# A change to a kernel

A Trainium2 kernel in raw Bass. Each change is traced through the code before it is run; then its result is given, and at the end why.

## The inputs

The reference program's inputs, by name, type and shape:

~~~text
x: float32 [128, 32, 512]
cond_512: float32 [128, 64]
L0_cond_weights: float32 [4, 32, 32, 3]
L0_cond_biases: float32 [4, 32]
L0_cond_mod_w: float32 [4, 32, 64]
L0_cond_mod_b: float32 [4, 32]
L0_ffn_w_gate_up: float32 [2752, 512]
L0_ffn_w_down: float32 [512, 1376]
L1_cond_weights: float32 [4, 32, 32, 3]
L1_cond_biases: float32 [4, 32]
L1_cond_mod_w: float32 [4, 32, 64]
L1_cond_mod_b: float32 [4, 32]
L1_ffn_up: float32 [16, 32, 128]
L1_ffn_down: float32 [16, 128, 32]
L1_ffn_perm: int32 [512]
~~~

## The kernel

This version passes the check below. Parts that the changes do not touch are left out, as marked.

~~~python
from contextlib import ExitStack
import numpy as np
import concourse.bass as bass
from concourse import mybir
F32 = mybir.dt.float32
F32R = mybir.dt.float32r
I32 = mybir.dt.int32
ALU = mybir.AluOpType
ACT = mybir.ActivationFunctionType
BATCH, CH, LEN = 128, 32, 512
P = 128
J = 4
NBLK = LEN // J
STYLE = 64
KT = 3
# ... lines 16 to 19 left out
TB = 16
TOK = TB * CH
TURNS = BATCH // TB
GB = 4
GROUPS = BATCH // GB
SUBS = TB // GB
HB = TB // 2
HN = HB * CH
INNER = NBLK - 2
TQ, TL, TU = 5, 7, 9
WINDOWS = 3 * J
FF = 1376
FCH = [(c, min(P, FF - c)) for c in range(0, FF, P)]
NF = len(FCH)
HEADS, HM = 16, 128
HPQ = P // CH
SEG = 3
# ... lines 37 to 39 left out
def compose_coefficients():
    kb = np.convolve(np.array(BLUR), np.array(BLUR)) * 2.0
# ... lines 42 to 49 left out
class Sems:
    def __init__(self, ctx, nc, L):
        def sem(name):
            return ctx.enter_context(nc.semaphore(f"{name}_{L}"))
# ... lines 54 to 62 left out
        self.piece_in = [sem(f"piece_in{i}") for i in range(4)]
# ... lines 64 to 66 left out
        self.rows_in = sem("rows_in")
        self.a4_in = sem("a4_in")
        self.res_in = [sem(f"res_in{s}") for s in range(SUBS)]
        self.out_done = [sem(f"out_done{s}") for s in range(SUBS)]
        self.e_in = [sem(f"e_in{hh}") for hh in range(2)]
        self.conv_ready = sem("conv_ready")
# ... lines 73 to 75 left out
        self.lifted = sem("lifted")
        self.kept = sem("kept")
        self.first_ready = sem("first_ready")
        self.act_done = sem("act_done")
# ... lines 80 to 85 stand in the diff
            self.hid_ready = sem("hid_ready")
            self.down_done = sem("down_done")
            self.ends_kept = sem("ends_kept")
        else:
            self.gathers = sem("gathers")
            self.onehot = sem("onehot")
            self.perm_ready = sem("perm_ready")
            self.t_high = sem("t_high")
            self.t_ready = sem("t_ready")
# ... lines 95 to 101 stand in the diff
STEP_LIFT = 36
STEP_STYLED = 47
class NetSteps:
    def __init__(self, g0, groups, vec_before, net_before):
# ... lines 106 to 109 left out
        self.before = vec_before
# ... lines 111 to 124 left out
def build(nc, d, out):
    x1_dram = nc.dram_tensor("x1_scratch", [BATCH, CH, J, NBLK], F32, kind="Internal").ap()
    x_of = [d["x0"], x1_dram]
    y_of = [x1_dram, out]
    a4_dram = [nc.dram_tensor(f"a4_rows_{L}", [BATCH, CH], F32, kind="Internal").ap() for L in range(2)]
    edge_dram = [nc.dram_tensor(f"edge_rows_{L}", [2 * SEG, J, GROUPS, GB, CH], F32, kind="Internal").ap()
                 for L in range(2)]
    MM = nc.tensor.matmul
    V = nc.vector
    with ExitStack() as top:
        def sb(name, shape, dt=F32, c=top):
            return c.enter_context(nc.sbuf_tensor(name, shape, dt))
        bank = [top.enter_context(nc.psum_tensor(f"bank{i}", [P, 512], F32)) for i in range(8)]
# ... lines 138 to 143 stand in the diff
        tg = sb("tg", [P, NTAB, GROUPS])
        bt = sb("bt", [P, 3, GROUPS])
        modb = sb("modb", [P, LAYERS])
        bias = sb("bias", [P, LAYERS])
# ... lines 148 to 158 left out
        with ExitStack() as place:
            before_rows = sb("before_rows", [P, SUBS * 512], F32, place)
        rows = sb("rows", [2 * SEG, SUBS, 512], F32R)
        pick = sb("pick", [2 * SEG, P], F32R)
        with ExitStack() as place:
            sb("before_e", [P, (2 * J + 1) * TOK - 2 * SEG * P], F32, place)
            mid_e = sb("mid_e", [P, 2 * SEG * P], F32R, place)
        taps_e = sb("taps_e", [P, WINDOWS, TOK])
        xin = sb("xin", [P, TB, NBLK])
        a4 = sb("a4", [KT * CH, TOK])
# ... lines 169 to 175 left out
        middle = taps_e[:, J - 1:2 * J + 1, :].rearrange("p w n -> p (w n)")
        fb = middle[:, 0:2048]
        pick_raw = a4[0:2 * SEG, 0:P]
# ... lines 179 to 196 left out
        def load_styles(sp, L):
            S = sems[L]
            for dst, src in ((cond, d["cond"]), (modw, d["modw"][L]), (wio, d["wio"][L]),
                             (modb[:], d["modb"][L])):
                sp.dma_start(dst, src).then_inc(S.style_in, 16)
        def load_lifts(sp, L):
            S = sems[L]
            for dst, src in ((w2r[:], d["w2r"][L]), (coef[:], d["coef"]), (w4[:], d["w4"][L]),
                             (bias[:], d["bias"][L]), (ident[:], d["ident"]), (lift1[:], d["lift1"][L]),
                             (lift3a[:], d["lift3a"][L]), (lift3b, d["lift3b"][L])):
                sp.dma_start(dst, src).then_inc(S.lift_in, 16)
        N_STYLE, N_LIFT = 4, 8
        def load_a4(q, L, t):
            q.dma_start(a4[:], a4_dram[L].rearrange("b o -> (b o)")[bass.ds(t * TOK, TOK)]
                        .partition_broadcast(KT * CH)).then_inc(sems[L].a4_in, 16)
        def spread(sp, L, hh):
            for g in range(J):
                tiles = 3 if g == 0 else 2
                for j in range(J):
                    sp.dma_start(taps_e[CH * j:CH * (j + 1), g + j:g + j + J * (tiles - 1) + 1:J,
                                        hh * HN:(hh + 1) * HN],
                                 h3[CH * g:CH * (g + 1), 0:tiles, :]).then_inc(sems[L].e_in[hh], 16)
        def style_products(pe, L, b):
            pe.wait_ge(sems[L].style_in, 16 * N_STYLE)
            for l in range(LAYERS):
                last = MM(b[:, l * BATCH:(l + 1) * BATCH], modw[:, l, :], cond, start=True, stop=True)
            last.then_inc(sems[L].prods, 1)
        def style_sums(pe, L, b):
            pe.wait_ge(sems[L].vec, STEP_SQ)
            for l in range(LAYERS):
                last = MM(b[:, l * BATCH:(l + 1) * BATCH], wsq[:, l, :, :].rearrange("p r o -> p (r o)"),
                          sq[:, l, :], start=True, stop=True)
            last.then_inc(sems[L].prods, 1)
# ... lines 230 to 291 left out
        def step(pe, L, t, n, banks):
# ... lines 293 to 295 left out
            if n > 0:
                pe.wait_ge(S.kept, STEPS * t + n)
            if st == 0:
                pe.wait_ge(S.seed, 4 * t + 2 * (hh + 1))
                MM(a[:, 0:HN], lift1[:, 0:P], r0, start=True, stop=True)
                last = MM(a[0:CH, HN:2 * HN], lift1[:, P:P + CH], r0, start=True, stop=True)
            if st == 1:
                la, lb = (x.rearrange("p a b -> p (a b)") for x in (lift2a[:], lift2b))
                for c0, m, at in ((0, P, 0), (P, 3 * CH, HN)):
                    MM(a[0:m, at:at + HN], la[:, c0:c0 + m], h1a[:], start=True, stop=False)
                    last = MM(a[0:m, at:at + HN], lb[:, c0:c0 + m], h1b, start=False, stop=True)
            if st == 2:
# ... lines 308 to 310 left out
                last = MM(b[0:CH, 0:HN], lift3a[:, 2 * P:2 * P + CH], h2a[:], start=True, stop=True)
            last.then_inc(S.lifted, 1)
# ... lines 313 to 320 left out
        def keep(dve, L, t, n, banks):
# ... lines 322 to 324 left out
            dve.wait_ge(S.lifted, STEPS * t + n + 1)
# ... lines 326 to 330 left out
            for dst, src, at, m in tiles:
                f = tab[0:m, (A2, A1, A0)[st], bass.ds(t * TB + hh * HB, HB)].unsqueeze(2).to_broadcast([m, HB, CH])
                last = V.tensor_tensor(dst.rearrange("p (b o) -> p b o", b=HB),
                                       src[0:m, at:at + HN].rearrange("p (b o) -> p b o", b=HB), f, ALU.mult)
            last.then_inc(S.kept, 1)
            if n == 0:
                first_matrix(dve, L, t, 1)
        def net_tiles(steps, one, two, ta, bd, e, banks, net_in):
            G = steps.groups
# ... lines 340 to 348 left out
        def net_products(pe, L, T, stage):
            S = sems[L]
            bd, at = T["bd"], T["steps"]
            G = at.groups
            banks = T["banks"][stage]
            def taps(dst, l, ks, moving):
                for n, (k, src) in enumerate(zip(ks, moving)):
                    last = MM(dst, bd[:, l * KT + k, :], src, start=(n == 0), stop=(n == len(ks) - 1))
                last.then_inc(S.net, 1)
# ... lines 358 to 361 left out
            if stage == 1:
                pe.wait_ge(S.net_in, T["net_in"])
# ... lines 364 to 375 left out
            if stage == 4:
                pe.wait_ge(S.vec, at.vb)
                dst = banks[0][:, 0:SEG * G * J].rearrange("p (s g j) -> p g s j", s=SEG, j=J)
                taps(dst, 3, range(KT), [T["nvb"][:, :, :, k:k + 7:2] for k in range(KT)])
            if stage == 5:
                pe.wait_ge(S.vec, at.o)
                for s in range(SEG):
                    last = nc.tensor.transpose(banks[0][0:G * J, s * P:(s + 1) * P],
                                               T["ta"][:, s * G * J:(s + 1) * G * J], ident[:])
                last.then_inc(S.net, 1)
        def net_values(dve, L, T, link, stage):
            S = sems[L]
            at = T["steps"]
            G = at.groups
            own = slice(at.g0, at.g0 + G)
            banks = T["banks"].get(stage)
            def evacuate(b, dst, g0, gn, n, fa_, fb_):
                src = b[:, 0:gn * SEG * n].rearrange("p (g s n) -> p g s n", g=gn, s=SEG)
# ... lines 394 to 407 left out
            if stage == 0:
# ... lines 409 to 411 left out
                else:
                    dve.wait_ge(sems[0].ends_kept, at.g0 + G)
# ... lines 414 to 425 left out
            if stage == 2:
                for c, (g0, gn) in enumerate(at.one_chunks):
# ... lines 428 to 430 left out
                    evacuate(banks[2 * c + 1], ny[:, g0:g0 + gn, :, 1:17:2], g0, gn, 8, A2, 1)
# ... lines 432 to 438 left out
            if stage == 3:
                for c, (g0, gn) in enumerate(at.v_chunks):
                    dve.wait_ge(S.net, at.p3 + c + 1)
                    evacuate(banks[c], nv[:, g0:g0 + gn, :, :], g0, gn, NV, A3, 2)
# ... lines 443 to 447 left out
            if stage == 4:
                dve.wait_ge(S.net, at.p4 + 1)
                src = banks[0][:, 0:SEG * G * J].rearrange("p (s g j) -> p s g j", s=SEG, j=J)
                d3 = tg[:, D3, own].unsqueeze(1).unsqueeze(3).to_broadcast([P, SEG, G, J])
                link(V.tensor_tensor(no, src, d3, ALU.mult))
                link(V.tensor_scalar(no, no, bias[:, 3:4], None, ALU.add))
                link.at(at.o)
            if stage == 5:
                dve.wait_ge(S.net, at.p5 + 1)
                src = banks[0][0:G * J, 0:SEG * P].rearrange("p (s n) -> p s n", s=SEG)
                link(V.tensor_copy(T["e"][:, 0], src))
                link(V.tensor_tensor(T["e"][:, 1], src, T["e"][:, 0].bitcast(F32), ALU.subtract))
                link.at(at.edge)
        def net_left(pe, L, T, stage):
            at = T["steps"]
            pe.wait_ge(sems[L].vec, (at.x, at.one, at.y, at.v, at.o, at.edge)[stage])
        def store_edges(sp, L, T, stored):
            at = T["steps"]
            sp.wait_ge(sems[L].vec, at.edge)
            G = at.groups
            for j in range(J):
                sp.dma_start(edge_dram[L][:, j, at.g0:at.g0 + G, :, :].rearrange("r g b o -> g r (b o)"),
                             T["e"][j * G:(j + 1) * G].rearrange("p r s n -> p (r s) n").bitcast(F32)
                             ).then_inc(sems[L].edge_out, 16)
            sp.wait_ge(sems[L].edge_out, 16 * J * stored)
        def load_x(sp, L, t):
            for j in range(J):
                sp.dma_start(xin[CH * j:CH * (j + 1), :, :],
                             x_of[L][bass.ds(t * TB, TB), :, j, :].rearrange("b c n -> c b n")
                             ).then_inc(sems[L].x_in, 16)
        def load_rows(sp, L, t):
            for j in range(J):
                sp.dma_start(rows[:].bitcast(F32).rearrange("r g (b j o) -> r (g b) j o", b=GB, j=J)[:, :, j, :],
                             edge_dram[L][:, j, bass.ds(t * SUBS, SUBS), :, :].rearrange("r g b o -> r (g b) o")
                             ).then_inc(sems[L].rows_in, 16)
        def load_res(sp, L, t, s, res):
            NR = res.shape[1]
            x_rows = x_of[L].rearrange("b c j n -> (b c) (j n)")
            sp.dma_start(res[:, s % NR, :], x_rows[bass.ds(t * TOK + s * P, P), :]).then_inc(sems[L].res_in[s % NR], 16)
        def store_out(sp, L, t, s, res):
            NR = res.shape[1]
            y_rows = y_of[L].rearrange("b c j n -> (b c) (j n)")
            sp.wait_ge(sems[L].out_ready, SUBS * t + s + 1 + OUT0)
            sp.dma_start(y_rows[bass.ds(t * TOK + s * P, P), :], res[:, s % NR, :]).then_inc(sems[L].out_done[s % NR], 16)
        def reload_res(sp, L, t, s, res):
            NR = res.shape[1]
            if L == 0:
                sp.wait_ge(sems[L].ends_kept, SUBS * t + s + 1)
            sp.wait_ge(sems[L].out_done[s % NR], 16 * (SUBS // NR * t + s // NR + 1))
            load_res(sp, L, *((t, s + NR) if s + NR < SUBS else (t + 1, s + NR - SUBS)), res)
        def sync_turn(sp, L, t, res, edges=None):
            S = sems[L]
            NR = res.shape[1]
            sp.wait_ge(S.conv_ready, SUBS * t + SUBS)
            load_x(sp, L, t + 1)
            load_rows(sp, L, t + 1)
            for hh in range(2):
                sp.wait_ge(S.kept, STEPS * t + STEPS + 3 * (hh + 1))
                spread(sp, L, hh)
            if edges is not None:
                store_edges(sp, L, edges, 2)
# ... lines 509 to 530 stand in the diff
            return MM(dst, w_lo, m_hi, start=False, stop=final)
        def z_view(z, g):
            return z[:, :, P * g:P * (g + 1)].rearrange("p j (b o) -> p b j o", b=GB)
        def z_bank(g):
            return bank[g][:, :].rearrange("p (b j o) -> p b j o", b=GB, j=J)
        def z_high_parts(act, L, t, z_hi):
            for g in range(SUBS):
                act.wait_ge(sems[L].conv_ready, SUBS * t + g + 1)
                nc.scalar.activation(z_view(z_hi, g), z_bank(g), ACT.Copy).then_inc(sems[L].z_high, 1)
        def z_low_parts(dve, L, t, z_hi, z_lo):
            for g in range(SUBS):
# ... lines 542 to 556 stand in the diff
            dn_lo = sb("dn_lo", [P, NF, LEN], F32R, ctx)
            hid = sb("hid", [P, 2, TOK], F32, ctx)
            res = sb("res0", [P, 2, TOK], F32, ctx)
            with ExitStack() as pre:
                wide = GROUPS * SEG
                two, ta, bd = (sb(f"net_{n}_0", [P, w], F32, pre)[:] for n, w in
                               (("two", wide * NZ), ("ta", wide * NZ), ("bd", LAYERS * KT * P)))
                e = sb("net_e_0", [P, 2 * SEG * P], F32R, pre)[:]
# ... lines 565 to 575 stand in the diff
            pieces += [(d["dn"][i0:i0 + m, :], dn_hi[0:m, i, :], dn_lo[0:m, i, :])
                       for i, (i0, m) in enumerate(FCH)]
            def pair(c):
                return bank[2 * (c % 2)], bank[2 * (c % 2) + 1]
# ... lines 580 to 583 left out
            NT = (GROUPS // 2) * SEG
# ... lines 585 to 592 left out
            with nc.Block() as block:
                @block.sync
                def _(sp):
                    load_styles(sp, 0)
                    sp.dma_start(pick_raw, d["pick"]).then_inc(pick_in, 16)
                    load_lifts(sp, 0)
                    sp.dma_start(xe1[:], d["xe0"]).then_inc(S.net_in, 16)
                    sp.dma_start(T["bd"], d["bd"][0]).then_inc(S.net_in, 16)
# ... lines 601 to 607 left out
                    sp.wait_ge(zeroed, 2)
                    for hh in range(2):
                        sp.wait_ge(S.kept, 3 * (hh + 1))
                        spread(sp, 0, hh)
                    store_edges(sp, 0, T, 1)
                    load_rows(sp, 0, 0)
                    sp.wait_ge(S.piece_lo, len(pieces))
                    for s in range(2):
                        load_res(sp, 0, 0, s, res)
                    with sp.Fori(0, TURNS - 1) as t:
                        sync_turn(sp, 0, t, res)
                    t = TURNS - 1
                    sp.wait_ge(S.conv_ready, SUBS * TURNS)
                    load_styles(sp, 1)
                    load_lifts(sp, 1)
                    sp.dma_start(T1["bd"], d["bd"][1]).then_inc(N.net_in, 16)
                    sp.wait_ge(N.vec, STEP_A4)
                    sp.dma_start(a4_dram[1], a4t[:]).then_inc(N.a4_out, 16)
                    sp.wait_ge(N.a4_out, 16)
                    load_a4(sp, 1, 0)
                    load_x(sp, 1, 0)
                    store_edges(sp, 1, T1, 1)
# ... lines 630 to 657 stand in the diff
                        i0, m = FCH[c]
                        if c >= 2:
                            pe.wait_ge(S.mul_done, NF * t + c - 1)
                        for which, ready in ((0, S.first_ready), (1, S.second_ready)):
                            if which == 1 and between is not None:
                                between()
                            col = which * FF + i0
                            dst = pair(c)[which][0:m, :]
                            for j in range(J):
                                last = three(dst, gu_hi[:, j, col:col + m], gu_lo[:, j, col:col + m],
                                             z_hi[:, j, :], z_lo[:, j, :], j == 0, j == J - 1)
                            last.then_inc(ready, 1)
                    def down(t, c):
                        i0, m = FCH[c]
                        pe.wait_ge(S.hid_ready, NF * t + c + 1)
                        for s in range(SUBS):
                            hi = hid_hi[0:m, c % 2, P * s:P * (s + 1)]
                            lo = hid_lo[0:m, c % 2, P * s:P * (s + 1)]
                            last = three(bank[4 + s][:, :], hi, lo, dn_hi[0:m, c, :], dn_lo[0:m, c, :],
                                         c == 0, c == NF - 1)
                            if c == NF - 1:
                                last.then_inc(S.acc_ready, 1)
                        if c < NF - 1:
                            last.then_inc(S.down_done, 1)
                    def bridge(t, c, place):
                        kind, n = BRIDGE.get(c, {}).get(place, (None, 0))
                        if kind is not None:
                            pe.wait_ge(S.mul_done, NF * t + c)
# ... lines 686 to 691 left out
                    def bridge_left(c):
                        for kind, n in BRIDGE.get(c, {}).values():
                            if kind == "style":
                                pe.wait_ge(N.vec, (STEP_SQ, STEP_SUMS, STEP_A4)[n])
                            if kind == "net":
                                net_left(pe, 1, T1, n)
# ... lines 698 to 704 stand in the diff
                        pe.wait_ge(S.z_ready, SUBS * t + SUBS)
                        for c in range(NF):
                            if more and 2 <= c <= STEPS:
                                pe.wait_ge(S.kept, STEPS * t + STEPS + c)
                            if not more:
# ... lines 710 to 714 left out
                            if c >= 1:
                                pe.wait_ge(S.mul_done, NF * t + c)
                            if more and 1 <= c < STEPS:
                                step(pe, 0, t + 1, c, other)
                            if not more:
                                bridge(t, c, 1)
                            if c == 1 and more:
                                pe.wait_ge(S.kept, STEPS * t + STEPS + 1)
# ... lines 723 to 728 stand in the diff
                    first = (bank[4], bank[5])
                    step(pe, 0, 0, 0, first)
                    step(pe, 0, 0, 1, first)
                    net_products(pe, 0, T, 1)
                    step(pe, 0, 0, 2, first)
                    step(pe, 0, 0, 3, first)
                    net_products(pe, 0, T, 2)
                    step(pe, 0, 0, 4, first)
                    step(pe, 0, 0, 5, first)
# ... lines 738 to 744 stand in the diff
                        turn(t, True)
                    turn(TURNS - 1, False)
                @block.scalar
# ... lines 748 to 762 stand in the diff
                            load_piece(i + 3)
                    def turn(t, more):
                        if more:
                            act.wait_ge(S.seed, 4 * t + 4)
                            load_a4(act, 0, t + 1)
                        z_high_parts(act, 0, t, z_hi)
                        for c in range(NF):
                            m = FCH[c][1]
                            act.wait_ge(S.first_ready, NF * t + c + 1)
                            if c >= 2:
                                act.wait_ge(S.hid_ready, NF * t + c - 1)
                            nc.scalar.activation(hid[0:m, c % 2, :], pair(c)[0][0:m, :], ACT.Silu).then_inc(S.act_done, 1)
                            if not more and c == 2:
                                style_root(act, 1)
# ... lines 777 to 782 stand in the diff
                    style_factors_1(dve, 0, link, bank[0])
                    style_factors_2(dve, 0, link, bank[1])
                    style_factors_3(dve, 0, link, bank[2])
                    first = (bank[4], bank[5])
                    dve.engine_nop().then_inc(S.out_ready, OUT0)
# ... lines 788 to 790 left out
                    net_values(dve, 0, T, link, 0)
                    keep(dve, 0, 0, 1, first)
                    net_values(dve, 0, T, link, 1)
# ... lines 794 to 796 left out
                    net_values(dve, 0, T, link, 2)
                    keep(dve, 0, 0, 5, first)
                    for n in range(3, 6):
                        net_values(dve, 0, T, link, n)
                    next_link = Link(dve, N.vec)
                    def bridge(c, place):
                        kind, n = BRIDGE.get(c, {}).get(place, (None, 0))
# ... lines 804 to 815 left out
                    def hidden(t, c, m):
                        k = c % 2
                        if c >= 2:
                            dve.wait_ge(S.down_done, (NF - 1) * t + c - 1)
                        V.tensor_copy(hid_hi[0:m, k, :], hid[0:m, k, :]).then_inc(S.high_done, 1)
                        dve.wait_ge(S.high_done, NF * t + c + 1)
                        V.tensor_tensor(hid_lo[0:m, k, :], hid[0:m, k, :], hid_hi[0:m, k, :].bitcast(F32),
                                        ALU.subtract).then_inc(S.hid_ready, 1)
                    def turn(t, more):
                        if more:
                            first_matrix(dve, 0, t + 1, 0)
                        z_low_parts(dve, 0, t, z_hi, z_lo)
                        if more:
                            keep(dve, 0, t + 1, 0, (bank[4], bank[5]))
                        for c in range(NF):
                            m = FCH[c][1]
                            if not more:
                                bridge(c, 0)
                            dve.wait_ge(S.act_done, NF * t + c + 1)
                            dve.wait_ge(S.second_ready, NF * t + c + 1)
                            V.tensor_tensor(hid[0:m, c % 2, :], hid[0:m, c % 2, :], pair(c)[1][0:m, :],
                                            ALU.mult).then_inc(S.mul_done, 1)
                            dve.wait_ge(S.mul_done, NF * t + c + 1)
                            hidden(t, c, m)
                            other = pair(c + 1)
                            if more and 1 <= c < STEPS:
# ... lines 842 to 865 stand in the diff
                                (("one", wide * NY), ("two", wide * NZ), ("ta", wide * NZ), ("bd", LAYERS * KT * P)))
            e = sb("net_e_1", [GROUPS // 2 * J, 2 * SEG * P], F32R, ctx)[:]
            z_hi = sb("z_hi_1", [P, J, TOK], F32R, ctx)
            z_lo = sb("z_lo_1", [P, J, TOK], F32R, ctx)
            NH = 2 * HPQ
            STEP_AT = {1: 1, 3: 2, 5: 3, 7: 4, 9: 5}
            hid = sb("hid1", [P, NH, TOK], F32, ctx)
            tp = sb("tp", [P, 2, 2, TOK], F32R, ctx)
            y_hi = sb("y_hi", [P, J, TOK], F32R, ctx)
            y_lo = sb("y_lo", [P, J, TOK], F32R, ctx)
            cbanks = (bank[6], bank[7])
            T2 = net_tiles(NetSteps(GROUPS // 2, GROUPS // 2, T1["steps"].edge, T1["steps"].p_end),
                           one, two, ta, bd, e, {1: cbanks[0:1], 2: cbanks, 3: cbanks, 4: cbanks[0:1],
                                                 5: cbanks[1:2]}, 32)
            NET_AT = {10: 1, 11: 2, 13: 3, 15: 4, 16: 5}
            obanks = (bank[0], bank[1], bank[6], bank[7])
# ... lines 882 to 891 stand in the diff
                    with sp.Fori(1, TURNS - 1) as t:
                        sync_turn(sp, 1, t, res)
                    for s in range(SUBS):
                        store_out(sp, 1, TURNS - 1, s, res)
                    for s in range(SUBS):
                        sp.wait_ge(S.out_done[s], 16 * TURNS)
                @block.gpsimd
                def _(pool):
                    G = nc.gpsimd
                    for i in range(4):
                        h = slice(4 * i, 4 * i + 4)
                        pool.wait_ge(S.piece_hi, i + 1)
                        G.tensor_tensor(up_lo[:, h, :], stage[:, h, :], up_hi[:, h, :].bitcast(F32),
                                        ALU.subtract).then_inc(S.piece_lo, 1)
                    pool.wait_ge(S.piece_in[1], 16 * 4)
                    G.tensor_copy(pcol[:], pcol_i[:]).then_inc(S.onehot, 1)
                    pool.wait_ge(S.onehot, 1)
                    for j in range(J):
                        G.tensor_scalar(scatter[:, j, :], posrow[:], pcol[:, j:j + 1], None, ALU.is_equal).then_inc(S.onehot, 1)
                @block.tensor
                def _(pe):
                    def permute(t, q):
                        if q >= 2:
                            pe.wait_ge(S.t_ready, J * t + q - 1)
                        dst = bank[q % 2][:, :]
                        for j in range(J):
                            w = gather[:, j, P * q:P * (q + 1)]
                            MM(dst, w, z_hi[:, j, :], start=(j == 0), stop=False)
                            last = MM(dst, w, z_lo[:, j, :], start=False, stop=(j == J - 1))
                        last.then_inc(S.perm_ready, 1)
                    def head_up(t, h):
# ... lines 923 to 925 left out
                        if h >= 2:
                            pe.wait_ge(S.act_done, HEADS * t + h - 1)
                        pair = h % HPQ // 2
                        own = slice(64 * pair, 64 * pair + 64)
                        MM(bank[2 + h % 2][:, :], up_hi[:, h, :], tp[:, q % 2, pair, :], start=True, stop=False)
                        MM(bank[2 + h % 2][:, :], up_lo[own, h, :], tp[own, q % 2, pair, :],
                           start=False, stop=True).then_inc(S.first_ready, 1)
                    def heads_down(t, q):
                        pe.wait_ge(S.act_done, HEADS * t + HPQ * (q + 1))
                        if q >= 2:
                            pe.wait_ge(S.y_ready, J * t + q - 1)
                        for r in range(HPQ):
                            h = HPQ * q + r
                            last = MM(bank[4 + q % 2][CH * r:CH * (r + 1), :], hd[:, h, :], hid[:, h % NH, :],
# ... lines 940 to 947 stand in the diff
                        pe.wait_ge(S.z_ready, SUBS * t + SUBS)
                        if first:
                            pe.wait_ge(S.gathers, 1 + J)
                        permute(t, 0)
                        permute(t, 1)
                        if first:
                            pe.wait_ge(S.piece_lo, 4)
                            pe.wait_ge(S.piece_in[2], 16)
                        for h in range(HEADS + 2):
                            if h < HEADS:
# ... lines 958 to 960 left out
                            if more and h in STEP_AT:
                                step(pe, 1, t + 1, STEP_AT[h], cbanks)
                            if first and h in NET_AT:
                                if NET_AT[h] == 1:
                                    pe.wait_ge(S.kept, 2 * STEPS)
                                else:
                                    net_left(pe, 1, T2, NET_AT[h] - 1)
# ... lines 968 to 970 left out
                        if more:
                            pe.wait_ge(S.kept, STEPS * t + 2 * STEPS)
                        if first:
                            net_left(pe, 1, T2, 5)
                            pe.wait_ge(S.onehot, 1 + J)
                        for qs in (range(J - 1), range(J - 1, J)):
                            for s in range(SUBS):
                                for q in qs:
                                    if s == 0:
                                        pe.wait_ge(S.y_ready, J * t + q + 1)
                                    MM(obanks[s][:, :], y_hi[:, q, P * s:P * (s + 1)], scatter[:, q, :],
                                       start=(q == 0), stop=False)
                                    last = MM(obanks[s][:, :], y_lo[:, q, P * s:P * (s + 1)], scatter[:, q, :],
# ... lines 984 to 989 stand in the diff
                    turn(TURNS - 1, False)
                def t_tail(t, q, act=None, dve=None):
                    if act is not None:
                        act.wait_ge(S.perm_ready, J * t + q + 1)
                        if q >= 2:
                            act.wait_ge(S.first_ready, HEADS * t + HPQ * (q - 1))
                        for pair in range(2):
                            own = slice(64 * pair, 64 * pair + 64)
                            nc.scalar.activation(tp[own, q % 2, pair, :], bank[q % 2][own, :], ACT.Copy).then_inc(S.t_high, 1)
                    else:
                        for pair in range(2):
                            own = slice(64 * pair, 64 * pair + 64)
                            rest = slice(64 - 64 * pair, P - 64 * pair)
                            dve.wait_ge(S.t_high, 2 * J * t + 2 * q + pair + 1)
                            last = V.tensor_tensor(tp[rest, q % 2, pair, :], bank[q % 2][own, :],
                                                   tp[own, q % 2, pair, :].bitcast(F32), ALU.subtract)
# ... lines 1006 to 1016 stand in the diff
                        h = slice(4 * i, 4 * i + 4)
                        nc.scalar.activation(up_hi[:, h, :], stage[:, h, :], ACT.Copy).then_inc(S.piece_hi, 1)
                    def turn(t, more):
                        if more:
# ... lines 1021 to 1025 left out
                        for h in range(HEADS + 2):
                            if h < HEADS:
                                act.wait_ge(S.first_ready, HEADS * t + h + 1)
                                if h >= NH:
                                    act.wait_ge(S.sum_ready, J * t + h // HPQ - 1)
                                nc.scalar.activation(hid[:, h % NH, :], bank[2 + h % 2][:, :], ACT.Gelu).then_inc(S.act_done, 1)
                            if h % 4 == 2 and 2 + h // 4 < J:
                                t_tail(t, 2 + h // 4, act=act)
                            if h >= 5 and h % 4 == 1:
                                q = (h - 5) // 4
                                act.wait_ge(S.sum_ready, J * t + q + 1)
                                nc.scalar.activation(y_hi[:, q, :], bank[4 + q % 2][:, :], ACT.Copy).then_inc(S.y_high, 1)
                    with act.Fori(0, TURNS - 1) as t:
                        turn(t, True)
                    turn(TURNS - 1, False)
                @block.vector
                def _(dve):
                    link = Link(dve, S.vec)
                    link.done = T1["steps"].edge
                    dve.engine_nop().then_inc(S.out_ready, OUT0)
                    dve.wait_ge(S.piece_in[1], 16 * 4)
                    V.tensor_copy(prow[:], prow_i[:]).then_inc(S.gathers, 1)
                    dve.wait_ge(S.gathers, 1)
                    for j in range(J):
                        V.tensor_scalar(gather[:, j, :], prow[:], poscol[:, j:j + 1], None, ALU.is_equal).then_inc(S.gathers, 1)
                    def turn(t, more, first=False):
                        if more:
                            first_matrix(dve, 1, t + 1, 0)
                        z_low_parts(dve, 1, t, z_hi, z_lo)
                        if more:
# ... lines 1056 to 1058 left out
                        for h in range(HEADS + 2):
                            if more and h in STEP_AT:
# ... lines 1061 to 1067 left out
                            if h >= 5 and h % 4 == 1:
                                q = (h - 5) // 4
                                dve.wait_ge(S.y_high, J * t + q + 1)
                                V.tensor_tensor(y_lo[:, q, :], bank[4 + q % 2][:, :], y_hi[:, q, :].bitcast(F32),
                                                ALU.subtract).then_inc(S.y_ready, 1)
                        add_residual(dve, 1, t, res, obanks)
                    turn(0, True, True)
                    with dve.Fori(1, TURNS - 1) as t:
                        turn(t, True)
                    turn(TURNS - 1, False)
def layouts(x, cond_512, w, perm, L1_ffn_up, L1_ffn_down, L0_ffn_w_gate_up, L0_ffn_w_down):
    f = np.float32
    a = {}
    a["x0"] = x.reshape(BATCH, CH, NBLK, J).transpose(0, 1, 3, 2)
    ends = np.stack([x[:, :, 0:2 * J], x[:, :, LEN - 2 * J:]], 2)
    a["xe0"] = ends.reshape(GROUPS, GB * CH, 2, 2 * J).transpose(1, 0, 2, 3)
    a["cond"] = cond_512.T
    per = {k: [] for k in ("modw", "modb", "bias", "wio", "bd", "lift1", "w2r", "lift3a", "lift3b", "w4")}
    for weights, biases, mod_w, mod_b in w:
        per["modw"].append(np.tile(mod_w.transpose(2, 0, 1), (1, 1, J)))
        per["modb"].append(np.tile(mod_b.T, (J, 1)))
        per["bias"].append(np.tile(biases.T, (GB, 1)))
        per["wio"].append(weights.transpose(2, 0, 3, 1))
        bd = np.zeros((P, LAYERS * KT, P), f)
        for l in range(LAYERS):
            for k in range(KT):
                m = weights[l, :, :, k] if l == 1 else weights[l, :, :, k].T
# ... lines 1095 to 1120 left out
    pick = np.zeros((2, SEG, P), f)
# ... lines 1122 to 1131 left out
    up = np.zeros((HPQ, CH, HEADS, HM), f)
# ... lines 1133 to 1163 left out
~~~

## The check

Each version is built for the chip and then run in the instruction-level simulator with its race detector on. The run must end, and the outputs must be finite and agree with the reference within bounds. A version can fail by a data race, a semaphore race, a deadlock, NaN or inf, wrong values, a read of memory that it has not written, or a refusal by the build. The simulator fills memory that was never written with NaN and refuses most reads of bytes that still belong to an earlier tile. The race detector takes semaphore waits and drains, with what follows from them, as order. Queue order serves between TensorE's matmuls and transposes, except in the row-tile case below; on another engine it does not order a compute instruction's write after an earlier compute instruction's read, whatever the distance. It also counts as data races, when nothing orders them, two engines on one PSUM bank and 32-partition quadrant, reads included; two matmuls from different row tiles of one tiling mode into one bank and quadrant; and two Pool instructions in which different Q7 cores both read or both write the same 16 partitions, the cores being counted from each operand's start partition. A wait on an engine's compute instruction covers its earlier compute instructions. Most reads of SBUF or PSUM bytes last written under another tensor's name are refused, padding included.

## Change 1, to the kernel above

~~~diff
--- before.py
+++ after.py
@@ -80,6 +80,7 @@
         self.acc_ready = sem("acc_ready")
         self.out_ready = sem("out_ready")
         if L == 0:
+            self.res_end_in = sem("res_end_in")
             self.second_ready = sem("second_ready")
             self.mul_done = sem("mul_done")
             self.high_done = sem("high_done")
@@ -95,7 +96,7 @@
             self.sum_ready = sem("sum_ready")
             self.y_high = sem("y_high")
             self.y_ready = sem("y_ready")
-OUT0 = 3
+OUT0 = 1
 E_DMAS = J * J
 STEPS = 6
 STEP_SQ, STEP_SUMS, STEP_TAB, STEP_A4 = 11, 12, 25, 26
@@ -138,6 +139,7 @@
         sems = [Sems(top, nc, L) for L in range(2)]
         zeroed = top.enter_context(nc.semaphore("zeroed"))
         pick_in = top.enter_context(nc.semaphore("pick_in"))
+        zeros_ready = top.enter_context(nc.semaphore("zeros_ready"))
         pick_ready = top.enter_context(nc.semaphore("pick_ready"))
         xe1 = sb("xe1", [P, GROUPS, 2, 2 * J])
         tab = sb("tab", [P, A3 + 1, BATCH])
@@ -509,22 +511,29 @@
             for s in range(SUBS):
                 store_out(sp, L, t, s, res)
                 reload_res(sp, L, t, s, res)
-        def convolve(pe, L, t):
+        def convolve(pe, L, t, zero_rows=None):
             S = sems[L]
             pe.wait_ge(S.x_in, 16 * J * t + 16 * J)
-            pe.wait_ge(S.rows_in, 16 * J * t + 16 * J)
+            if zero_rows is None:
+                pe.wait_ge(S.rows_in, 16 * J * t + 16 * J)
             for g in range(SUBS):
                 if g % 2 == 0:
                     pe.wait_ge(S.e_in[g // 2], 16 * E_DMAS * t + 16 * E_DMAS)
-                MM(bank[g][:, :], pick[:], rows[:, g, :], start=True, stop=False)
+                MM(bank[g][:, :], pick[:], rows[:, g, :] if zero_rows is None else zero_rows,
+                   start=True, stop=False)
                 for bb in range(GB):
                     b = GB * g + bb
                     dst = bank[g][0:INNER, P * bb:P * (bb + 1)].rearrange("p (j o) -> p j o", j=J)
                     for s in (-1, 0, 1):
                         last = MM(dst, xin[:, b, 1 + s:1 + s + INNER],
                                   taps_e[:, J * (1 - s):J * (2 - s), CH * b:CH * (b + 1)],
-                                  start=False, stop=(bb == GB - 1 and s == 1))
-                last.then_inc(S.conv_ready, 1)
+                                  start=False, stop=(bb == GB - 1 and s == 1 and zero_rows is None))
+                if zero_rows is None:
+                    last.then_inc(S.conv_ready, 1)
+            if zero_rows is not None:
+                pe.wait_ge(S.rows_in, 16 * J * t + 16 * J)
+                for g in range(SUBS):
+                    MM(bank[g][:, :], pick[:], rows[:, g, :], start=False, stop=True).then_inc(S.conv_ready, 1)
         def three(dst, w_hi, w_lo, m_hi, m_lo, first, final):
             MM(dst, w_hi, m_hi, start=first, stop=False)
             MM(dst, w_hi, m_lo, start=False, stop=False)
@@ -542,15 +551,33 @@
                 dve.wait_ge(sems[L].z_high, SUBS * t + g + 1)
                 V.tensor_tensor(z_view(z_lo, g), z_bank(g), z_view(z_hi, g).bitcast(F32),
                                 ALU.subtract).then_inc(sems[L].z_ready, 1)
-        def add_residual(dve, L, t, res, banks):
+        def add_residual(dve, L, t, res, banks, end=None):
             S = sems[L]
             NR = res.shape[1]
             for s in range(SUBS):
                 dve.wait_ge(S.acc_ready, SUBS * t + s + 1)
+                if end is not None and s >= 2:
+                    dve.wait_ge(S.res_end_in, 16)
+                    V.tensor_tensor(end[:, s % 2, :], banks[s][:, :], end[:, s % 2, :], ALU.add).then_inc(S.out_ready, 1)
+                    continue
                 dve.wait_ge(S.res_in[s % NR], 16 * (SUBS // NR * t + s // NR + 1))
                 V.tensor_tensor(res[:, s % NR, :], banks[s][:, :], res[:, s % NR, :], ALU.add).then_inc(S.out_ready, 1)
         with ExitStack() as ctx:
             S, N = sems
+            with ExitStack() as second:
+                up_hi = sb("up_hi", [P, HEADS, HM], F32R, second)
+                up_lo = sb("up_lo", [P, HEADS, HM], F32R, second)
+                hd = sb("hd", [HM, HEADS, CH], F32, second)
+                gather = sb("gather", [P, J, LEN], F32R, second)
+                scatter = sb("scatter", [P, J, LEN], F32R, second)
+                stage = sb("stage", [P, HEADS, HM], F32, second)
+                prow_i = sb("prow_i", [P, LEN], I32, second)
+                pcol_i = sb("pcol_i", [P, J], I32, second)
+                prow = sb("prow", [P, LEN], F32, second)
+                pcol = sb("pcol", [P, J], F32, second)
+                posrow = sb("posrow", [P, LEN], F32, second)
+                poscol = sb("poscol", [P, J], F32, second)
+                second_bytes = 4 * (4 * HEADS * HM - HEADS * HM + HEADS * CH + 2 * J * LEN + 3 * LEN + 3 * J)
             gu_hi = sb("gu_hi", [P, J, 2 * FF], F32R, ctx)
             gu_lo = sb("gu_lo", [P, J, 2 * FF], F32R, ctx)
             dn_hi = sb("dn_hi", [P, NF, LEN], F32R, ctx)
@@ -565,11 +592,14 @@
                 T = net_tiles(NetSteps(0, GROUPS, STEP_STYLED, 0), before_rows[:], two, ta, bd, e,
                               {1: bank[0:2], 2: (bank[2], bank[3], bank[6], bank[7]), 3: bank[0:4],
                                4: bank[6:7], 5: bank[7:8]}, 32)
+            with ExitStack() as place:
+                res_end = sb("res_end", [P, 2, TOK], F32, place)
             z_hi = sb("z_hi_0", [P, J, TOK], F32R, ctx)
             z_lo = sb("z_lo_0", [P, J, TOK], F32R, ctx)
             hid_hi = sb("hid_hi", [P, 2, TOK], F32R, ctx)
             hid_lo = sb("hid_lo", [P, 2, TOK], F32R, ctx)
-            stage = [hid[:, 0, :], hid[:, 1, :], res[:, 0, :], res[:, 1, :]]
+            places = [hid[:, 0, :], hid[:, 1, :], res[:, 0, :], res[:, 1, :]]
+            zero_rows = hid_lo[0:2 * SEG, 0, :]
             cuts = [(j, a, min(a + 512, 2 * FF)) for j in range(J) for a in range(0, 2 * FF, 512)]
             pieces = [(d["gu"][j, :, a:b], gu_hi[:, j, a:b], gu_lo[:, j, a:b]) for j, a, b in cuts]
             N_GU = len(pieces)
@@ -630,28 +660,36 @@
                     load_rows(sp, 1, 0)
                     sp.wait_ge(N.kept, 3)
                     spread(sp, 1, 0)
+                    sp.wait_ge(S.second_ready, NF * TURNS)
+                    x_rows = x_of[0].rearrange("b c j n -> (b c) (j n)")
+                    sp.dma_start(res_end[:], x_rows[t * TOK + 2 * P:(t + 1) * TOK, :]
+                                 .rearrange("(s p) n -> p s n", p=P)).then_inc(S.res_end_in, 16)
+                    sp.wait_ge(N.kept, 6)
+                    spread(sp, 1, 1)
                     for s in range(SUBS):
-                        store_out(sp, 0, t, s, res)
-                        if s < 2:
-                            reload_res(sp, 0, t, s, res)
+                        store_out(sp, 0, t, s, res if s < 2 else res_end)
                 @block.gpsimd
                 def _(pool):
                     for i, (src, hi, lo) in enumerate(pieces):
                         if i == 2:
                             nc.gpsimd.memset(taps_e[:, 0:J - 1, :], 0.0).then_inc(zeroed, 1)
                             nc.gpsimd.memset(taps_e[:, 2 * J + 1:3 * J, :], 0.0).then_inc(zeroed, 1)
-                        raw = stage[i % 4][0:hi.shape[0], 0:hi.shape[1]]
+                        raw = places[i % 4][0:hi.shape[0], 0:hi.shape[1]]
                         pool.wait_ge(S.piece_hi, i + 1)
                         nc.gpsimd.tensor_tensor(lo, raw, hi.bitcast(F32), ALU.subtract).then_inc(S.piece_lo, 1)
-                    with pool.Fori(0, TURNS) as t:
+                    def keep_ends(t, s, tile):
+                        pool.wait_ge(S.out_ready, SUBS * t + s + 1 + OUT0)
+                        tile = tile[:, s % 2, :].rearrange("p (j n) -> p n j", j=J)
+                        ends = xe1[:, bass.ds(t * SUBS + s, 1), :, :]
+                        for e, n0 in ((0, 0), (1, NBLK - 2)):
+                            last = nc.gpsimd.tensor_copy(ends[:, 0, e, :].rearrange("p (n j) -> p n j", j=J),
+                                                         tile[:, n0:n0 + 2, :])
+                        last.then_inc(S.ends_kept, 1)
+                    with pool.Fori(0, TURNS - 1) as t:
                         for s in range(SUBS):
-                            pool.wait_ge(S.out_ready, SUBS * t + s + 1 + OUT0)
-                            tile = res[:, s % 2, :].rearrange("p (j n) -> p n j", j=J)
-                            ends = xe1[:, bass.ds(t * SUBS + s, 1), :, :]
-                            for e, n0 in ((0, 0), (1, NBLK - 2)):
-                                last = nc.gpsimd.tensor_copy(ends[:, 0, e, :].rearrange("p (n j) -> p n j", j=J),
-                                                             tile[:, n0:n0 + 2, :])
-                            last.then_inc(S.ends_kept, 1)
+                            keep_ends(t, s, res)
+                    for s in range(SUBS):
+                        keep_ends(TURNS - 1, s, res if s < 2 else res_end)
                 @block.tensor
                 def _(pe):
                     def gate_up(t, c, between=None):
@@ -698,7 +736,6 @@
                             if kind == "step":
                                 pe.wait_ge(N.kept, n + 1)
                     def turn(t, more):
-                        convolve(pe, 0, t)
                         pe.wait_ge(S.out_ready, SUBS * t + OUT0)
                         if more:
                             step(pe, 0, t + 1, 0, (bank[4], bank[5]))
@@ -723,6 +760,11 @@
                             if c >= 1:
                                 down(t, c - 1)
                         down(t, NF - 1)
+                        pe.wait_ge(S.mul_done, NF * t + NF)
+                        if more:
+                            convolve(pe, 0, t + 1)
+                        else:
+                            convolve(pe, 1, 0)
                     style_products(pe, 0, bank[0])
                     style_sums(pe, 0, bank[1])
                     style_flip(pe, 0, bank[2])
@@ -738,7 +780,10 @@
                     net_products(pe, 0, T, 3)
                     net_products(pe, 0, T, 4)
                     net_products(pe, 0, T, 5)
+                    net_left(pe, 0, T, 3)
                     pe.wait_ge(pick_ready, 1)
+                    pe.wait_ge(zeros_ready, 1)
+                    convolve(pe, 0, 0, zero_rows)
                     net_left(pe, 0, T, 5)
                     pe.wait_ge(S.piece_lo, len(pieces))
                     with pe.Fori(0, TURNS - 1) as t:
@@ -748,15 +793,17 @@
                 def _(act):
                     def load_piece(i):
                         src, hi, lo = pieces[i]
-                        act.dma_start(stage[i % 4][0:hi.shape[0], 0:hi.shape[1]], src).then_inc(S.piece_in[i % 4], 16)
+                        act.dma_start(places[i % 4][0:hi.shape[0], 0:hi.shape[1]], src).then_inc(S.piece_in[i % 4], 16)
                     for i in range(4):
                         load_piece(i)
                     act.wait_ge(pick_in, 16)
                     nc.scalar.activation(pick[:], pick_raw, ACT.Copy).then_inc(pick_ready, 1)
                     style_root(act, 0)
+                    act.wait_ge(zeroed, 1)
+                    nc.scalar.activation(zero_rows, taps_e[0:2 * SEG, 0, :], ACT.Copy).then_inc(zeros_ready, 1)
                     for i, (src, hi, lo) in enumerate(pieces):
                         act.wait_ge(S.piece_in[i % 4], 16 * (i // 4 + 1))
-                        nc.scalar.activation(hi, stage[i % 4][0:hi.shape[0], 0:hi.shape[1]],
+                        nc.scalar.activation(hi, places[i % 4][0:hi.shape[0], 0:hi.shape[1]],
                                              ACT.Copy).then_inc(S.piece_hi, 1)
                         if i >= 1 and i + 3 < len(pieces):
                             act.wait_ge(S.piece_lo, i)
@@ -777,6 +824,12 @@
                     with act.Fori(0, TURNS - 1) as t:
                         turn(t, True)
                     turn(TURNS - 1, False)
+                    act.wait_ge(S.second_ready, NF * TURNS)
+                    for dst, src in ((prow_i[:], d["perm_row"].partition_broadcast(P)), (pcol_i[:], d["perm_col"]),
+                                     (posrow[:], d["pos_row"].partition_broadcast(P)), (poscol[:], d["pos_col"])):
+                        act.dma_start(dst, src).then_inc(N.piece_in[1], 16)
+                    act.dma_start(stage[:], d["up"]).then_inc(N.piece_in[0], 16)
+                    act.dma_start(hd[:], d["hd"]).then_inc(N.piece_in[2], 16)
                 @block.vector
                 def _(dve):
                     link = Link(dve, S.vec)
@@ -842,24 +895,13 @@
                                 keep(dve, 0, t + 1, c, other)
                             if not more:
                                 bridge(c, 1)
-                        add_residual(dve, 0, t, res, bank[4:8])
+                        add_residual(dve, 0, t, res, bank[4:8], None if more else res_end)
                     with dve.Fori(0, TURNS - 1) as t:
                         turn(t, True)
                     turn(TURNS - 1, False)
         with ExitStack() as ctx:
             B, S = sems
-            up_hi = sb("up_hi", [P, HEADS, HM], F32R, ctx)
-            up_lo = sb("up_lo", [P, HEADS, HM], F32R, ctx)
-            hd = sb("hd", [HM, HEADS, CH], F32, ctx)
-            gather = sb("gather", [P, J, LEN], F32R, ctx)
-            scatter = sb("scatter", [P, J, LEN], F32R, ctx)
-            stage = sb("stage", [P, HEADS, HM], F32, ctx)
-            prow_i = sb("prow_i", [P, LEN], I32, ctx)
-            pcol_i = sb("pcol_i", [P, J], I32, ctx)
-            prow = sb("prow", [P, LEN], F32, ctx)
-            pcol = sb("pcol", [P, J], F32, ctx)
-            posrow = sb("posrow", [P, LEN], F32, ctx)
-            poscol = sb("poscol", [P, J], F32, ctx)
+            sb("second_tiles", [P, second_bytes // 4], F32, ctx)
             res = sb("res1", [P, SUBS, TOK], F32, ctx)
             wide = (GROUPS // 2) * SEG
             one, two, ta, bd = (sb(f"net_{n}_1", [P, w], F32, ctx)[:] for n, w in
@@ -882,10 +924,8 @@
             with nc.Block() as block:
                 @block.sync
                 def _(sp):
-                    sp.wait_ge(S.kept, STEPS)
-                    spread(sp, 1, 1)
                     for s in range(2):
-                        sp.wait_ge(B.out_done[s], 16 * 2 * TURNS)
+                        sp.wait_ge(B.out_done[s], 16 * (2 * TURNS))
                     for s in range(SUBS):
                         load_res(sp, 1, 0, s, res)
                     sync_turn(sp, 1, 0, res, T2)
@@ -940,8 +980,6 @@
                                       start=True, stop=True)
                         last.then_inc(S.sum_ready, 1)
                     def turn(t, more, first=False):
-                        pe.wait_ge(S.out_ready, SUBS * t + OUT0 - 2)
-                        convolve(pe, 1, t)
                         pe.wait_ge(S.out_ready, SUBS * t + OUT0)
                         if more:
                             step(pe, 1, t + 1, 0, cbanks)
@@ -984,6 +1022,9 @@
                                               start=False, stop=(q == J - 1))
                                 if q == J - 1:
                                     last.then_inc(S.acc_ready, 1)
+                        if more:
+                            pe.wait_ge(S.out_ready, SUBS * t + 2 + OUT0)
+                            convolve(pe, 1, t + 1)
                     turn(0, True, True)
                     with pe.Fori(1, TURNS - 1) as t:
                         turn(t, True)
@@ -1006,11 +1047,8 @@
                         last.then_inc(S.t_ready, 1)
                 @block.scalar
                 def _(act):
-                    for dst, src in ((prow_i[:], d["perm_row"].partition_broadcast(P)), (pcol_i[:], d["perm_col"]),
-                                     (posrow[:], d["pos_row"].partition_broadcast(P)), (poscol[:], d["pos_col"])):
-                        act.dma_start(dst, src).then_inc(S.piece_in[1], 16)
-                    act.dma_start(stage[:], d["up"]).then_inc(S.piece_in[0], 16)
-                    act.dma_start(hd[:], d["hd"]).then_inc(S.piece_in[2], 16)
+                    for s in range(2):
+                        act.wait_ge(B.out_done[s], 16 * (2 * TURNS))
                     act.dma_start(T2["bd"], d["bd"][1]).then_inc(S.net_in, 16)
                     act.wait_ge(S.piece_in[0], 16)
                     for i in range(4):
~~~

### Trace

1. Hunks in order.
- `Sems`: adds `res_end_in` for L 0. `OUT0` goes from 3 to 1. Adds semaphore `zeros_ready`.
- `convolve`: optional `zero_rows` opens banks 0-3 with zeros, and the `pick`/`rows` matmuls close the groups.
- `add_residual`: optional `end` tile for s = 2, 3.
- Tiles: the second part's tiles are placed early under `second`, freed, and covered later by `second_tiles`. `res_end` lies over the start of `z_hi_0`. `stage` becomes `places`. `zero_rows` is `hid_lo[0:6, 0, :]`.
- sync: `res_end` load, `spread(sp, 1, 1)` moved into the first block, last stores without reloads.
- gpsimd: `keep_ends` helper, last turn unrolled.
- tensor: convolve moved to the end of the previous turn, and the first one before the loop.
- scalar: waits `zeroed`, copies zeros, increments `zeros_ready`. Second-part loads move to the end of its first block.
- Second block: waits and loads removed, convolve moved.

2. `OUT0`. The first block's `engine_nop` adds 1 and PE waits `SUBS * t + OUT0`: 1 at t=0, 5 at t=1, 29 at t=7. Each residual adds 1, so 4t+1 means that all of turn t-1 is done. `store_out` and `keep_ends` wait 4t+s+1+1, which is residual s of turn t. The removed `OUT0 - 2` wait would now be -1, and its replacement is `SUBS * t + 2 + OUT0`. Counts agree.

3. Is the new convolve in the turn safe on banks 0-3? In part 0, `pair(c)` uses those banks. Scalar reads one bank of the pair and vector the other, and `mul_done` at NF*t+11 follows the `act_done` wait, so it covers both. In part 1, banks 0 and 1 are `obanks[0:2]`, freed by residuals 0 and 1 (out_ready 4t+3). Banks 2 and 3 are read by scalar's Gelu, which precedes `y_high` and `y_ready`, and PE has waited for those. Closed by those waits. The banks of `BRIDGE` in the last turn stand in left-out lines and are not judged.

4. `res_end` is 4096 bytes over the first half of `z_hi_0`. Its DMA waits `second_ready` at 88, PE's last gate_up increment, so the z_hi matmuls are over. `res_end_in` reaches 16 before vector reads. The `res_in` count for slot 0 at t=7 is 16*15, from one initial load and two in each of seven turns. `out_done[s]` ends at 16*16, which is `16 * (2 * TURNS)`. Closed.

5. Second-part tiles. Elements per partition are 3*2048 + 512 + 4096 + 1536 + 12 = 12300, or 49200 bytes, equal to `second_bytes`. They lie over `gu_hi` (44032 bytes) and the start of `gu_lo`. The early DMAs wait `second_ready` 88, so the last gate_up has read both. If the allocator rounded each 16-byte tile up, `poscol` could reach past 49200 into `res1`. The rounding of `sbuf_tensor` is not printed, so this stays open.

6. First convolve. Banks 0-3 held stage 3 of the net, and `net_left(pe, 0, T, 3)` waits for `at.v`. The group in each bank opens with `start=True` over 128 partitions and 512 columns, so the closing `pick` matmul with `start=False` adds. The Trainium skill's PSUM page states that a matmul without `first_mm` adds where the bit is set. The four open groups are in different banks. Arithmetic closes.

7. Who writes `zero_rows`? Scalar does, from `taps_e[0:2 * SEG, 0, :]`, after `act.wait_ge(zeroed, 1)`. Two questions follow: is the source still zero, and can the wait be met?

8. Source still zero? `spread` with g=0, j=0 writes `taps_e[0:32, 0:9:4, ...]`, which includes window 0 on partitions 0-31. Sync waits `zeroed` 2 and `S.kept` 3 before it, and nothing there waits `zeros_ready`. No printed chain orders scalar's read before that DMA, so an unordered read and write is possible. It matters only if scalar gets past its wait.

9. Can the wait be met? `zeroed` is incremented by gpsimd's two memsets, inside its pieces loop:
- i=0: the `if i == 2` is false, then `pool.wait_ge(S.piece_hi, 1)`.
- i=1: `pool.wait_ge(S.piece_hi, 2)`.
- i=2: only now the memsets with `.then_inc(zeroed, 1)`.

So `zeroed` stays at 0 until gpsimd has seen `piece_hi` at 1 and at 2.

10. Who increments `piece_hi` of part 0? Scalar's loop `for i, (src, hi, lo) in enumerate(pieces)`, with `ACT.Copy).then_inc(S.piece_hi, 1)`. That loop stands after the added `act.wait_ge(zeroed, 1)` in the same program. The other printed incrementer is in the second block, where `S` is `sems[1]`.

11. Trace by hand. Scalar issues loads of pieces 0 to 3, waits `pick_in` 16, copies `pick`, runs `style_root`, and then waits `zeroed` >= 1 with the value 0. `piece_in[0..3]` reach 16, but scalar does not reach the Copy of piece 0. `piece_hi` is 0. Gpsimd stands at i=0 waiting `piece_hi` >= 1. Each waits on the other.

12. Could another engine break the ring? Gpsimd's program in the first block is printed whole before the wait, with no increment ahead of the loop. Sync only waits `zeroed` (`sp.wait_ge(zeroed, 2)`). The vector and tensor lines printed do not increment `zeroed` or `piece_hi`. An increment of `zeroed` hidden in a left-out line would make the exact wait of 2 on sync meaningless, since the two memsets already supply 2. Each piece i is matched one to one with `piece_hi` i+1 by scalar's loop, so a further increment there would break the subtract's guard. Nothing printed opens the ring.

13. Spread of the stall: sync sits at `zeroed` 2, so no `spread` and no `e_in`. PE sits at the latest at `zeros_ready` 1. The race of step 8 is never reached, because scalar never issues that copy.

14. Remaining place: in part 1, `sync_turn` issues loads and spreads for t+1 before any store wait, so convolve(t+1) at the end of turn t has its inputs. No second cycle there.

15. Ranking. The ring between scalar (`zeroed` before `piece_hi`) and gpsimd (`piece_hi` 1 and 2 before `zeroed`) holds on every schedule, at the start of the kernel. The unordered read of window 0 and the possible rounding of small tiles lie behind it. The forecast is a deadlock in the first block.

Verdict before the run: it deadlocks (chance of passing: 3 in 100).

### Result

The version deadlocked.

~~~text
DeadlockException: Deadlock detected!
simulate(): machine quiescent with 43 timeline(s) still parked — deadlock:
  core 0 I-1870: parked on SemWait { wait: SyncWait { sync_type: semaphore, id: 191, ant_name: Some("zeroed"), wait_mode: sem_ge_imm, wait_value: Some(1), wait_reg: None }, receive_overhead_ns: 8 }
  core 0 I-2325: parked on SemWait { wait: SyncWait { sync_type: semaphore, id: 126, ant_name: Some("e_in0_0"), wait_mode: sem_ge_imm, wait_value: Some(256), wait_reg: None }, receive_overhead_ns: 7 }
  core 0 I-376: parked on SemWait { wait: SyncWait { sync_type: semaphore, id: 113, ant_name: Some("piece_hi_0"), wait_mode: sem_ge_imm, wait_value: Some(1), wait_reg: None }, receive_overhead_ns: 35 }
[cut]
~~~

## Trying a fix

Steps 9 to 11 found it: I-1870 is scalar's wait for `zeroed` 1, and I-376 waits for `piece_hi_0` 1, as gpsimd's i=0 does. The copy must follow two `piece_hi` increments. Step 8's race goes too: window 11 on partitions 0-5 is never spread into.

~~~diff
--- before.py
+++ after.py
@@ -800,7 +800,9 @@
                     nc.scalar.activation(pick[:], pick_raw, ACT.Copy).then_inc(pick_ready, 1)
                     style_root(act, 0)
-                    act.wait_ge(zeroed, 1)
-                    nc.scalar.activation(zero_rows, taps_e[0:2 * SEG, 0, :], ACT.Copy).then_inc(zeros_ready, 1)
                     for i, (src, hi, lo) in enumerate(pieces):
+                        if i == 2:
+                            act.wait_ge(zeroed, 2)
+                            nc.scalar.activation(zero_rows, taps_e[0:2 * SEG, 3 * J - 1, :],
+                                                 ACT.Copy).then_inc(zeros_ready, 1)
                         act.wait_ge(S.piece_in[i % 4], 16 * (i // 4 + 1))
                         nc.scalar.activation(hi, places[i % 4][0:hi.shape[0], 0:hi.shape[1]],
~~~

Scalar supplies `piece_hi` 1 and 2 before it waits, so gpsimd reaches both memsets and `zeroed` reaches 2. The copy reads window 11, which the second memset fills and no later spread touches on partitions 0-5. The main risks were hidden by the deadlock: `hid_lo` may lie over a net tile whose width is not printed, and rounding of the small second-part tiles may push `poscol` into `res1`. Chance of passing: 57 in 100.

The patched version failed with a data race.

~~~text
RaceCondition: Single-core race (core 0)
WRITE(res1) without proper synchronization with prior op WRITE(poscol) that updates piece_in1_1 to 64, but this WRITE only waited on piece_in1_1 >= 0. Both are SDMA packets (numbered per (queue, engine) ring, over the whole run, in the order their producers registered them): prior is packets on HWDGE queue of Activation (qActDynamicHW) engines 0,1,2,3,4,5,6,7,8,9,10,11,12,13,14,15 (#45 on engine 0); current is packets on HWDGE queue of SP (qSPDynamicHW) engines 0,1,2,3,4,5,6,7,8,9,10,11,12,13,14,15 (#463 on engine 0): different DMA queues, and nothing but a waited semaphore orders packets acro [cut]
[cut]
~~~

### A second try, on top of the first

The first fault is gone: the run reached the loads of `res1`, and step 5's open question now shows. The message names an Activation DMA into `poscol` and a later SP DMA into `res1`, in different queues, with no wait on `piece_in1_1` between them. The two tiles share bytes. Nine of the second part's tiles total 49152 bytes; `pcol_i`, `pcol` and `poscol` have 16 each. Two tiles that share bytes although 49200 were reserved mean that each small tile is rounded up on its own, while `second_tiles`, set by the change's unrounded `second_bytes`, rounds once. A wait on `piece_in1_1` would only order the writes; `res1` would still overwrite `poscol`. The reservation must match the real layout. Three reserved tiles of the small tiles' shape take the same rounding, whatever it is.

~~~diff
--- before.py
+++ after.py
@@ -904,5 +904,7 @@
         with ExitStack() as ctx:
             B, S = sems
-            sb("second_tiles", [P, second_bytes // 4], F32, ctx)
+            sb("second_tiles", [P, second_bytes // 4 - 3 * J], F32, ctx)
+            for i in range(3):
+                sb(f"second_small{i}", [P, J], F32, ctx)
             res = sb("res1", [P, SUBS, TOK], F32, ctx)
             wide = (GROUPS // 2) * SEG
~~~

The large tiles total 49152 bytes, and the three small ones are rounded exactly as before, so `res1` starts where it did in the passing kernel, past `poscol`. The second part's space total therefore equals that kernel's. What remains is a fault behind this one in the second block, in the moved convolve or in a left-out line; the printed waits there were counted and hold. Chance of passing: 85 in 100.

The patched version passed the check.

The run confirms that ring and overlap are gone; it was not run on a chip. Both faults are cured and the change is kept, with the zero copy now behind two pieces. The switch to window `3 * J - 1` and the wait for `zeroed` 2 were not tested alone. "The copy must follow two `piece_hi` increments" is too strict: putting the memsets before gpsimd's loop also opens the ring, left-out lines permitting. "The reservation must match the real layout" is too strict as well: a larger reservation also keeps `res1` off `poscol`, if it fits.

## Why change 1 failed

The rule of the ring comes from the code: each program reaches its increment only after its own earlier wait. Before the change, scalar waited for no memset ahead of its pieces loop, so gpsimd always got its two counts. A chip would hang too (not run); the Trainium skill's page on debugging hangs names unsatisfiable semaphore waits as a cause.

The runs showed a second fault. A stand-in that keeps bytes free must be at least as large as the tiles it stands for as they are placed, rounding included; a sum of their element sizes is not enough. Before the change the second part's tiles were allocated in its own `ctx`, directly ahead of `res1`, so the allocator itself kept them apart.

The trace in hindsight. The forecast of a deadlock was right. Steps 9 to 11 decided it, and they hold. Step 12 partly argues about left-out lines, and the message bears it out. Step 13 is consistent with the parked `e_in0_0`, whose waiter may stand in a left-out line.

The deadlock hid the rounding doubt of step 5. The first try's run settled it: `poscol` does reach into `res1`. Step 5's sum of 49200 bytes is right as a sum of the unrounded sizes, and the step left the rounding open.

The race of step 8 was never run. Spread with g=0, j=0 writes windows 0, 4 and 8 on partitions 0-31, over the source of the copy. The patched version reads window 11 there, which no `spread` writes on those partitions, so that race cannot arise in it.

To carry over. When a wait is added ahead of a loop, find where the awaited increment sits in the other engine's program, and check whether the waits before it need increments from the loop now held back. For a borrowed source of zeros, also check which later DMA overwrites those partitions and windows. When one tile stands in for several, count their rounding too.
